# A change to a kernel

A Trainium2 kernel in raw Bass. Each change is traced through the code before it is run; then its result is given, and at the end why.

## The inputs

The reference program's inputs, by name, type and shape:

~~~text
L0_attn_a_hidden_states: float32 [8, 1024, 256]
L0_attn_a_mu_x: float32 [256]
L0_attn_a_W_x1: float32 [160, 256]
L0_attn_a_W_x2: float32 [256, 160]
L0_attn_a_x_bias: float32 [5, 256]
L0_attn_a_W_r: float32 [128, 256]
L0_attn_a_W_k: float32 [128, 256]
L0_attn_a_W_v: float32 [256, 256]
L0_attn_a_W_g: float32 [256, 256]
L0_attn_a_A_w: float32 [64, 256]
L0_attn_a_B_w: float32 [128, 64]
L0_attn_a_b_w: float32 [128]
L0_attn_a_bonus: float32 [4, 32]
L0_attn_a_gn_weight: float32 [256]
L0_attn_a_gn_bias: float32 [256]
L0_attn_a_W_o: float32 [256, 256]
L0_attn_b_Wqkv: float32 [256, 768]
L0_attn_b_bqkv: float32 [768]
L0_attn_b_Wout: float32 [256, 256]
L0_attn_b_bout: float32 [256]
L0_ffn_fast_b: float32 [16, 16]
L0_ffn_w_fc: float32 [1024, 256]
L0_ffn_w_proj: float32 [256, 1024]
L0_ffn_u: float32 [1024, 16]
L0_ffn_v: float32 [16, 256]
L0_ffn_gate: float32 []
~~~

## The kernel

This version passes the check below. Parts that the changes do not touch are left out, as marked.

~~~python
import math
from contextlib import ExitStack
import numpy as np
from concourse import mybir
# ... lines 5 to 10 stand in the diff
P = 128
BATCH, SEQ, DIM = 8, 1024, 256
KT = DIM // P
TOKENS = BATCH * SEQ
BANK = 512
CHUNK = BANK
CT = CHUNK // P
CHUNKS = TOKENS // CHUNK
EPS = 1e-5
HEADS_A, KD, VD, LOWRANK, GATERANK, MIXES = 4, 128, 256, 32, 64, 5
HK, HV = KD // HEADS_A, VD // HEADS_A
SUB = 32
# ... lines 23 to 30 stand in the diff
HEADS, HD, GROUP = 16, 16, 4
GROUPS = HEADS // GROUP
# ... lines 33 to 42 left out
    return [(2 * float(m), 2.0 ** (int(e) - 1)) for m, e in zip(mantissa, exponent)]
def constants():
# ... lines 45 to 54 stand in the diff
    i, j = np.arange(QB)[:, None], q[None, :] // P
    sign, near = np.where(i == j, np.where(i < CT, -1, 1), np.sign(i - j)), np.arange(P)
    c["c_qrows"] = np.concatenate([(picked * (q % P))[1:QB - 1], picked])
    c["c_krows"] = np.ones((STACK - SHIFTROW, SEQ))
    c["c_kbias"] = np.concatenate([-power * sign[1:QB - 1], power * (sign * (q % P) - P * np.abs(i - j))], 1)
    short = np.minimum(0, 2 * (near[None, :] - near[:, None]))
# ... lines 61 to 69 left out
class Ring:
    def __init__(self, places, free):
        self.places, self.free, self.taken, self.at = places, [free] * len(places), 0, {}
    def take(self, name, used_up):
        i = self.taken % len(self.places)
        self.taken += 1
        self.at[name] = self.places[i]
        before, self.free[i] = self.free[i], used_up
        return self.places[i], before
# ... lines 79 to 95 left out
def recurrent_mixer(nc, banks, x_in, x_out, d):
    with nc.cleanup_on_exit(), ExitStack() as ctx:
# ... lines 98 to 104 stand in the diff
        w_r, w_k = sb("w_r", [P, KT, KD]), sb("w_k", [P, KT, KD])
        w_v, w_g, w_o = sb("w_v", [P, KT, VD]), sb("w_g", [P, KT, VD]), sb("w_o", [P, KT, DIM])
        w_a, w_b = sb("w_a", [P, KT, GATERANK]), sb("w_b", [GATERANK, KD])
        b_w, bonus = sb("b_w", [P, 1]), sb("bonus", [P, 1])
        gn_w, gn_b = sb("gn_w", [P, KT]), sb("gn_b", [P, KT])
        v_mean, by_head = sb("v_mean", [P, KT * HEADS_A]), sb("by_head", [P, HEADS_A])
# ... lines 111 to 114 left out
        xn_t = [sb(f"xn_t{i}", [P, KT, 1 + CHUNK]) for i in range(2)]
        deltas = [sb(f"delta{i}", [P, KT, CHUNK]) for i in range(2)]
# ... lines 117 to 119 left out
        gate_low = sb("gate_low", [GATERANK, CHUNK])
        decay = [sb(f"decay{i}", [P, 2 * CHUNK]) for i in range(2)]
        q = [sb(f"q{i}", [P, CHUNK]) for i in range(2)]
        k = [sb(f"k{i}", [P, CHUNK]) for i in range(2)]
        q_up = [[q[i]] + [sb(f"q_up{i}_{l}", [P, CHUNK]) for l in range(1, TREE + 1)] for i in range(2)]
        k_up = [[k[i]] + [sb(f"k_up{i}_{l}", [P, CHUNK]) for l in range(1, TREE + 1)] for i in range(2)]
        offset = np.cumsum([0] + [CHUNK >> l for l in range(TREE + 1)]).tolist()
# ... lines 127 to 133 stand in the diff
        spread_state = [sb(f"spread_state{i}", [P, HEADS_A, HV]) for i in range(2)]
        o_bufs = [sb(f"o{i}", [P, CT, VD]) for i in range(2)]
# ... lines 136 to 142 stand in the diff
        summed, headed = sem("summed"), sem("headed")
        stats_made, moments = sem("stats_made"), sem("moments")
        eps_added, norm_scale = sem("eps_added"), sem("norm_scale")
        xn_made = sem("xn_made")
        xn_turned, xt_made = sem("xn_turned"), sem("xt_made")
        carried = sem("carried")
# ... lines 149 to 155 stand in the diff
        v_ready, v_made = sem("v_ready"), sem("v_made")
# ... lines 157 to 163 stand in the diff
        o_squared, o_power, o_eps, o_rstd = sem("o_squared"), sem("o_power"), sem("o_eps"), sem("o_rstd")
        o_scaled, o_gated = sem("o_scaled"), sem("o_gated")
        o_turned, o_t_made = sem("o_turned"), sem("o_t_made")
        y_ready, y_added = sem("y_ready"), sem("y_added")
        ORDER = (1, 0, 2, 3, 4)
        MIXED = ((0, 0), (1, 0), (0, 1), (1, 1), (2, 0), (3, 0), (2, 1), (3, 1), (4, 0), (4, 1))
        SCALED = [max(i for i, (j, _) in enumerate(MIXED) if j == mix) + 1 for mix in range(MIXES)]
# ... lines 171 to 179 stand in the diff
            names = " ".join("abc"[:len(ap.shape) - 1])
            pairs = ap.rearrange(f"{names} (n two m) -> {names} n two m", two=2, m=1 << l)
            return pairs[:, :, 1, :] if len(ap.shape) == 2 else pairs[:, :, :, 1, :]
# ... lines 183 to 189 left out
        def tensor(pe):
            def normalize(c):
                xt = xn_t[c % 2]
# ... lines 193 to 199 stand in the diff
                            pe.wait_ge(xn_made, 4 * c + i + 1)
                        turn = pe.transpose(b[:, i * P:(i + 1) * P], xn[i][:, kt * P:(kt + 1) * P], ident[:, :])
                    turn.then_inc(xn_turned, 1)
                    if kt == 0:
                        yield
# ... lines 205 to 211 stand in the diff
                    pe.matmul(b[0:rows, :], w_x1[:, 0, m * P:m * P + rows], mixed_x[:, 0, :], start=True, stop=False)
                    pe.matmul(b[0:rows, :], w_x1[:, 1, m * P:m * P + rows], mixed_x[:, 1, :], start=False, stop=True).then_inc(z_ready, 1)
                    yield
            def prepare(c):
                par = c % 2
                z = zs[par]
                def mix_in(turn):
                    for i in (turn, turn + 1):
                        j, kt = MIXED[i]
# ... lines 221 to 241 stand in the diff
                            pe.matmul(out, mix(j)[:, 0, tok:tok + P], w[:, 0, :], start=True, stop=False)
                            last = pe.matmul(out, mix(j)[:, 1, tok:tok + P], w[:, 1, :], start=False, stop=True)
                        last.then_inc(ready, 1)
                        yield
                pe.wait_ge(z_made, 2 * c + 2)
                for turn in (0, 2, 4, 6):
                    mix_in(turn)
                    yield
# ... lines 250 to 256 stand in the diff
                project(w_r, 1, "r", (q_made, c + 1), r_ready)
                yield
                project(w_k, 2, "k", (k_made, c + 1), k_ready)
# ... lines 260 to 268 stand in the diff
                for _ in range(TREE - 4):
                    yield
            def recur(c):
                par = c % 2
                qs, ks = q_up[par], k_up[par]
                for tree in (tree_dve, tree_pool, tree_act):
                    pe.wait_ge(tree, TREE * (c + 1))
                pe.wait_ge(v_made, 2 * c + 2)
# ... lines 277 to 309 stand in the diff
                        r = h * HK
# ... lines 311 to 317 stand in the diff
                        pe.matmul(b[:, 0:VD], qs[TREE][:, tok:tok + P], spread_state[now][:, :, :].rearrange("p h n -> p (h n)"),
                                  start=True, stop=False)
                    pe.wait_ge(near_placed, t + 1)
                    for h in range(HEADS_A):
                        last = pe.matmul(b[:, h * HV:(h + 1) * HV], weights[:, h, :], v[par][:, i, h * HV:(h + 1) * HV],
# ... lines 323 to 332 left out
            def finish(c):
                o = o_bufs[c % 2]
                for _ in range(4):
# ... lines 336 to 342 stand in the diff
                    turn.then_inc(o_turned, 1)
# ... lines 344 to 350 stand in the diff
                    pe.matmul(b[:, 0:DIM], o_t[:, 1, i * P:(i + 1) * P], w_o[:, 1, :], start=False, stop=True).then_inc(y_ready, 1)
                    yield
            pe.wait_ge(first_in, 16 * FIRSTS)
            pe.wait_ge(zeroed, 1)
# ... lines 355 to 358 left out
        def scalar(act):
            def normalize(c):
                xt, z = xn_t[c % 2], zs[c % 2]
                yield
                yield
# ... lines 364 to 373 stand in the diff
                yield
                for m in range(2):
                    act.wait_ge(z_ready, 2 * c + m + 1)
# ... lines 377 to 383 stand in the diff
                    act.wait_ge(o_ready, CT * (c + 1))
                    act.wait_ge(state_made, CT * (c + 1))
            def prepare(c):
                par = c % 2
                dec = decay[par]
                levels = carry(c)
                for _ in range(4):
                    yield
# ... lines 392 to 414 stand in the diff
                for m in range(KT):
# ... lines 416 to 422 stand in the diff
            def carry(c):
                qs, ks = q_up[c % 2], k_up[c % 2]
                act.wait_ge(k_made, c + 1)
                for l in range(TREE):
                    blocks = lambda ap: ap.rearrange("p (n two m) -> p n two m", two=2, m=1 << l)
                    if l:
                        act.wait_ge(tree_dve, TREE * c + l)
                        act.wait_ge(tree_pool, TREE * c + l)
                        act.wait_ge(tree_act, TREE * c + l)
                    act.activation(blocks(qs[l + 1][:, :])[:, :, 0, :], blocks(qs[l][:, :])[:, :, 0, :], ACT.Copy)
                    act.activation(blocks(ks[l + 1][:, :])[:, :, 1, :], blocks(ks[l][:, :])[:, :, 1, :],
                                   ACT.Copy).then_inc(tree_act, 1)
                    yield
            def recur(c):
                par, o = c % 2, o_bufs[c % 2]
# ... lines 438 to 463 stand in the diff
                    if i + 1 < CT:
# ... lines 465 to 468 left out
            def finish(c):
                o = o_bufs[c % 2]
                act.wait_ge(o_made, CT * (c + 1))
# ... lines 472 to 474 left out
                for _ in range(4):
# ... lines 476 to 482 stand in the diff
            act.wait_ge(first_in, 16 * FIRSTS)
            act.wait_ge(zeroed, 1)
# ... lines 485 to 488 left out
        def vector(dve):
            def normalize(c):
                par, x = c % 2, xs[c % X_BUFS]
                xt, delta = xn_t[par], deltas[par]
# ... lines 493 to 506 left out
                for i in range(CT):
                    dve.tensor_scalar(xn[i][:, :], x[:, i, :], mean_var[:, i, 0:1], norm_rstd[:, i:i + 1],
                                      ALU.subtract, ALU.mult).then_inc(xn_made, 1)
                yield
                yield
                yield
# ... lines 513 to 519 stand in the diff
                    dve.wait_ge(z_ready, 2 * c)
                for kt in range(KT):
                    last = dve.scalar_tensor_tensor(out=mixed_x[:, kt, :], in0=delta[:, kt, :], scalar=mu_x[:, kt:kt + 1],
                                                    in1=xt[:, kt, 1:], op0=ALU.mult, op1=ALU.add)
                last.then_inc(mixed_x_made, 1)
                yield
                yield
# ... lines 527 to 541 stand in the diff
                yield
                for _ in range(2):
                    next(levels)
                    yield
# ... lines 546 to 552 stand in the diff
                yield from levels
            def carry(c):
                qs, tots = q_up[c % 2], totals[c % 2]
                dve.wait_ge(q_made, c + 1)
                dve.wait_ge(decay_made, 2 * c + 2)
                if c >= 2:
                    dve.wait_ge(o_ready, CT * (c - 1))
                    dve.wait_ge(state_made, CT * (c - 1))
                for l in range(TREE):
                    blocks = lambda ap: ap.rearrange("p (n two m) -> p n two m", two=2, m=1 << l)
                    tot = tots[l].rearrange("p (n two) -> p n two", two=2)
                    if l:
                        dve.wait_ge(tree_act, TREE * c + l)
                        dve.wait_ge(tree_dve, TREE * c + l)
                    dve.tensor_tensor(blocks(qs[l + 1][:, :])[:, :, 1, :], blocks(qs[l][:, :])[:, :, 1, :],
                                      spread(tot[:, :, 0], 1 << l), ALU.mult)
                    dve.tensor_tensor(tots[l + 1], tot[:, :, 0], tot[:, :, 1], ALU.mult).then_inc(tree_dve, 1)
                    yield
            def recur(c):
                par = c % 2
# ... lines 573 to 596 stand in the diff
                        dve.wait_ge(state_spread, t)
                    if t % QB == 0:
                        dve.tensor_copy(then[:, :], kv[:, 0:HV]).then_inc(state_made, 1)
                    else:
                        dve.scalar_tensor_tensor(out=then[:, :], in0=now[:, :], scalar=totals[par][TREE][:, i:i + 1],
                                                 in1=kv[:, 0:HV], op0=ALU.mult, op1=ALU.add).then_inc(state_made, 1)
# ... lines 603 to 610 left out
            def finish(c):
# ... lines 612 to 615 left out
                dve.tensor_reduce(rstd[:, :], groups(o_sq), axis=AX.X, op=ALU.add).then_inc(o_power, 1)
# ... lines 617 to 619 left out
                dve.tensor_tensor(groups(o[:, :, :]), groups(o[:, :, :]), spread(rstd[:, :], HV), ALU.mult).then_inc(o_scaled, 1)
                for _ in range(4):
# ... lines 622 to 631 stand in the diff
                dve.wait_ge(summed, 1)
                dve.tensor_scalar(v_mean[:, :], v_mean[:, :], 1.0 / HV, None, ALU.mult).then_inc(summed, 1)
                dve.wait_ge(summed, 2)
                dve.tensor_tensor(heads, heads, spread(v_mean[:, :], HV), ALU.subtract).then_inc(readied, 1)
# ... lines 636 to 641 left out
            dve.wait_ge(zeroed, 1)
# ... lines 643 to 646 left out
        def gpsimd(pool):
            def normalize(c):
                xt = xn_t[c % 2]
# ... lines 650 to 652 left out
                pool.tensor_scalar(norm_rstd[:, :], mean_var[:, :, 1], EPS, None, ALU.add).then_inc(eps_added, 1)
                pool.wait_ge(eps_added, c + 1)
                pool.tensor_tensor(norm_rstd[:, :], norm_rstd[:, :], minus_half[:, :], ALU.pow).then_inc(norm_scale, 1)
                yield
# ... lines 657 to 663 stand in the diff
                    pool.wait_ge(xt_made, 2 * c)
                    pool.tensor_copy(xt[:, :, 0:1], xn_t[1 - c % 2][:, :, CHUNK:CHUNK + 1]).then_inc(carried, 1)
                for _ in range(4):
# ... lines 667 to 676 stand in the diff
            def carry(c):
                qs, ks, tots = q_up[c % 2], k_up[c % 2], totals[c % 2]
                pool.wait_ge(k_made, c + 1)
                pool.wait_ge(decay_made, 2 * c + 2)
                if c >= 2:
                    pool.wait_ge(o_ready, CT * (c - 1))
                for l in range(TREE):
                    blocks = lambda ap: ap.rearrange("p (n two m) -> p n two m", two=2, m=1 << l)
                    tot = tots[l].rearrange("p (n two) -> p n two", two=2)
                    if l:
                        pool.wait_ge(tree_act, TREE * c + l)
                        pool.wait_ge(tree_dve, TREE * c + l)
                        pool.wait_ge(tree_pool, TREE * c + l)
# ... lines 690 to 692 left out
                    pool.tensor_tensor(blocks(ks[l + 1][:, :])[:, :, 0, :], blocks(ks[l][:, :])[:, :, 0, :],
                                       spread(tot[:, :, 1], 1 << l), ALU.mult).then_inc(tree_pool, 1)
                    yield
            def recur(c):
                yield
                for i in range(CT):
# ... lines 699 to 701 left out
                    pool.wait_ge(state_made, t + 1)
                    if t:
                        pool.wait_ge(o_ready, t)
                    pool.tensor_tensor(spread_state[(t + 1) % 2][:, :, :], state[(t + 1) % 2][:, :].unsqueeze(1).to_broadcast([P, HEADS_A, HV]),
                                       spread(by_head[:, :], HV), ALU.mult).then_inc(state_spread, 1)
                    yield
            def finish(c):
                yield
                pool.wait_ge(o_power, c + 1)
                pool.tensor_scalar(rstd[:, :], rstd[:, :], 1.0 / HV, EPS, ALU.mult, ALU.add).then_inc(o_eps, 1)
# ... lines 712 to 715 left out
                pool.wait_ge(o_t_made, 2 * c + 2)
                pool.wait_ge(gated, 2 * c + 2)
                pool.tensor_tensor(o_t[:, :, :], o_t[:, :, :], gate[c % 3][:, :, :], ALU.mult).then_inc(o_gated, 1)
# ... lines 719 to 723 left out
            pool.memset(half[:, :], -0.5).then_inc(zeroed, 1)
            pool.wait_ge(zeroed, 1)
# ... lines 726 to 729 left out
        def sync(sp):
# ... lines 731 to 736 left out
            def store(c):
                sp.wait_ge(y_added, CT * (c + 1))
# ... lines 739 to 741 left out
            sp.dma_start(ident[:, :], d["c_ident"]).then_inc(first_in, 16)
            sp.dma_start(mu_x[:, :], d["mu_x"]).then_inc(first_in, 16)
            again = slice((MIXES - 1) * LOWRANK, MIXES * LOWRANK)
            sp.dma_start(w_x1[:, :, 0:MIXES * LOWRANK], tiled(d["W_x1"])).then_inc(first_in, 16)
            sp.dma_start(w_x1[:, :, MIXES * LOWRANK:], tiled(d["W_x1"][:, again])).then_inc(first_in, 16)
# ... lines 747 to 749 left out
            sp.dma_start(w_x2[LOWRANK:2 * LOWRANK, MIXES - 1, :], d["W_x2"][again, :]).then_inc(weights_in, 16)
            sp.dma_start(x_bias[:, :, :], d["x_bias"]).then_inc(weights_in, 16)
# ... lines 752 to 754 left out
            sp.dma_start(b_w[:, :], column(d["b_w"])).then_inc(weights_in, 16)
            sp.dma_start(bonus[:, :], column(d["bonus"].rearrange("h k -> (h k)"))).then_inc(weights_in, 16)
            sp.dma_start(mask[:, :], d["c_mask"]).then_inc(weights_in, 16)
# ... lines 758 to 773 left out
def feed_forward(nc, banks, x_in, x_out, d, tag, prepared):
    with nc.cleanup_on_exit(), ExitStack() as ctx:
        sb = lambda n, s, dt=F32: ctx.enter_context(nc.sbuf_tensor(f"{tag}_{n}", s, dt))
        sem = lambda n: nc.alloc_semaphore(f"{tag}_{n}")
        COPIES = 3
        ROWS = COPIES * SUB
        X_BUFS = 5
        first_use = not prepared
        ident = sb("ident", [P, P])
# ... lines 783 to 788 left out
        if first_use:
            fc, proj = sb("fc", [P, HT, DIM]), sb("proj", [P, KT, HIDDEN])
            u, v, fast_b = sb("u", [P, HT, RANK]), sb("v", [RANK, DIM]), sb("fast_b", [RANK, RANK])
            gate, gate_fc = sb("gate", [P, 1]), sb("gate_fc", [P, HT])
            scale_proj = sb("scale_proj", [P, KT])
            upper, lower = sb("upper", [P, HT]), sb("lower", [P, HT])
# ... lines 795 to 814 left out
        low_ready, low_hi_made, low_made = sem("low_ready"), sem("low_hi_made"), sem("low_made")
        h_ready, relu_made, square_made = sem("h_ready"), sem("relu_made"), sem("square_made")
        r_hi_made, r_lo_made = sem("r_hi_made"), sem("r_lo_made")
        y_ready, y_scaled, y_added = sem("y_ready"), sem("y_scaled"), sem("y_added")
# ... lines 819 to 825 left out
        normal, high, back = ([banks[:, i, :] for i in r] for r in (range(2), range(2, 5), range(5, 8)))
# ... lines 827 to 836 left out
        def tensor(pe):
# ... lines 838 to 897 left out
            def up(c):
                x_hi, x_lo, low = x_hi_bufs[c % 2], x_lo_bufs[c % 2], low_bufs[c % 2]
# ... lines 900 to 910 left out
            def down(c):
                par = c % 2
# ... lines 913 to 932 left out
        def scalar(act):
# ... lines 934 to 944 left out
            def normalize(c):
                x_hi, low = x_hi_bufs[c % 2], low_bufs[c % 2]
# ... lines 947 to 981 left out
        def vector(dve):
# ... lines 983 to 1037 left out
            def normalize(c):
                x, x_hi, x_lo, low = xs[c % X_BUFS], x_hi_bufs[c % 2], x_lo_bufs[c % 2], low_bufs[c % 2]
# ... lines 1040 to 1070 left out
            def up(c):
                par = c % 2
# ... lines 1073 to 1181 left out
def attention(nc, banks, x_in, x_out, d):
    with nc.cleanup_on_exit(), ExitStack() as ctx:
        sb = lambda n, s, dt=F32: ctx.enter_context(nc.sbuf_tensor("b_" + n, s, dt))
        sem = lambda n: nc.alloc_semaphore("b_" + n)
        GW = GROUP * HD
        VW = HD + 1
        SLOT = P // GROUP
        SETS, X_BUFS = 3, 2
        ALL = BATCH * GROUPS
        PAIRS = GROUP // ROWGROUPS
        PARTS = P // STACK
        WIDTH = BANK // 2
        ident, halves = sb("ident", [P, P]), sb("halves", [P, PARTS, P], BF16)
# ... lines 1195 to 1242 left out
        y_ready, y_made, y_added, y_biased = sem("y_ready"), sem("y_made"), sem("y_added"), sem("y_biased")
# ... lines 1244 to 1301 left out
        def tensor(pe):
# ... lines 1303 to 1321 left out
            def make_values(b):
                xn_t = xn_ts[b % 2]
# ... lines 1324 to 1330 left out
            def make_stacks(g):
                b, hg = divmod(g, GROUPS)
                xn_t = xn_ts[b % 2]
# ... lines 1334 to 1365 left out
            def weigh(t, use, kb, part):
# ... lines 1367 to 1371 left out
                for i in range(GROUP):
                    last = pe.matmul(values[i * SLOT:i * SLOT + VW, cols], v[:, kb, hg * GROUP + i, :],
                                     p_t[(2 * t + i % 2) % P_BUFS][:, i // 2, cols], start=kb == 0 and part == 0, stop=kb == QB - 1 and part == 1,
                                     tile_position=(0, i * SLOT))
# ... lines 1376 to 1430 left out
            m, _ = misc.take(("bias",), (bias_made, 1))
# ... lines 1432 to 1436 left out
        def scalar(act):
            def normalize(b):
                xn_t = xn_ts[b % 2]
# ... lines 1440 to 1457 left out
            def make_stacks(g):
                hg = g % GROUPS
                for half in range(HALVES):
# ... lines 1461 to 1467 left out
                    act.activation(qk_hi[:, cols], m, ACT.Identity, bias=b_scaled[:, hg:hg + 1],
                                   scale=scale_qk[:, 0:1]).then_inc(qk_hi_made, 1)
                    act.activation(qk[:, cols], m, ACT.Identity, bias=b_scaled[:, hg:hg + 1],
                                   scale=scale_qk[:, 0:1]).then_inc(qk_made, 1)
# ... lines 1472 to 1600 left out
            dve.tensor_tensor(b_out[:, :], b_out[:, :], misc.at["bias",][:, 0:DIM], ALU.add).then_inc(bias_made, 1)
# ... lines 1602 to 1765 left out
def build(nc, d, out):
    with ExitStack() as ctx:
        banks = ctx.enter_context(nc.psum_tensor("banks", [P, 8, BANK], F32))
# ... lines 1769 to 1800 left out
~~~

## The check

Each version is built for the chip and then run in the instruction-level simulator with its race detector on. The run must end, and the outputs must be finite and agree with the reference within bounds. A version can fail by a data race, a semaphore race, a deadlock, NaN or inf, wrong values, a read of memory that it has not written, or a refusal by the build. The simulator fills memory that was never written with NaN and refuses most reads of bytes that still belong to an earlier tile.

## Change 1, to the kernel above

~~~diff
--- before.py
+++ after.py
@@ -5,6 +5,7 @@
 F32 = mybir.dt.float32
 BF16 = mybir.dt.bfloat16
 F32R = mybir.dt.float32r
+I32 = mybir.dt.int32
 ALU = mybir.AluOpType
 ACT = mybir.ActivationFunctionType
 AX = mybir.AxisListType
@@ -23,8 +24,7 @@
 BLOCK = 64
 NEARBY = 6
 LEVEL = [0] + [BLOCK + l * BLOCK // 2 for l in range(NEARBY)]
-MASKED = LEVEL[NEARBY - 1]
-LEVELS_ADDED = NEARBY - 2
+LEVELS_ADDED = NEARBY - 1
 TREE = 7
 HIDDEN, RANK = 1024, 16
 HT = HIDDEN // P
@@ -45,10 +45,9 @@
     c = {"c_ident": np.eye(P, dtype=np.float32)}
     s, t = np.arange(P)[:, None] % BLOCK, np.arange(BLOCK)[None, :]
     parts = [(s == t) | (s // 2 == t // 2) & (s % 2 == 0) & (t % 2 == 1)]
-    for level in range(1, NEARBY - 1):
+    for level in range(1, NEARBY):
         m = 1 << level
         parts.append(((s // (2 * m) == t // (2 * m)) & (s // m % 2 == 0))[:, t[0] // m % 2 == 1])
-    parts.append(s < BLOCK // 2)
     c["c_mask"] = np.concatenate(parts, 1).astype(np.float32)
     q, power = np.arange(SEQ), np.asarray([power for _, power in slopes()])[:, None, None]
     picked = (q[None, :] // P == np.arange(QB)[:, None]).astype(np.float32)
@@ -98,7 +97,8 @@
         sb = lambda n, s, dt=F32: ctx.enter_context(nc.sbuf_tensor("a_" + n, s, dt))
         sem = lambda n: nc.alloc_semaphore("a_" + n)
         X_BUFS = 5
-        ident, mask = sb("ident", [P, P]), sb("mask", [P, MASKED + 1])
+        ident, mask = sb("ident", [P, P]), sb("mask", [P, LEVEL[NEARBY]])
+        mask_bits = sb("mask_bits", [P, LEVEL[NEARBY]], I32)
         mu_x, x_bias = sb("mu_x", [P, KT]), sb("x_bias", [P, MIXES, KT])
         w_x1 = sb("w_x1", [P, KT, (MIXES + 1) * LOWRANK])
         w_x2 = sb("w_x2", [P, MIXES, DIM])
@@ -127,7 +127,7 @@
         totals = [[decay[i][:, offset[l]:offset[l + 1]] for l in range(TREE + 1)] for i in range(2)]
         v = [sb(f"v{i}", [P, CT, VD]) for i in range(2)]
         gate = [sb(f"gate{i}", [P, KT, CHUNK]) for i in range(3)]
-        masked = [sb(f"masked{i}", [P, HEADS_A, MASKED]) for i in range(2)]
+        masked = [sb(f"masked{i}", [P, HEADS_A, BLOCK]) for i in range(2)]
         pair = [sb(f"pair{i}", [P, HEADS_A, P]) for i in range(2)]
         k_tok = [sb(f"k_tok{i}", [P, P]) for i in range(2)]
         state = [sb(f"state{i}", [P, HV]) for i in range(2)]
@@ -136,7 +136,7 @@
         o_t = sb("o_t", [P, KT, CHUNK])
         o_sq = o_t[:, :, :].rearrange("p k (a n) -> p (k a) n", n=VD)
         rstd, half = sb("rstd", [P, CT * HEADS_A]), sb("half", [P, CT * HEADS_A])
-        products = banks[:, 4:8, :]
+        products = banks[:, 6:8, :].rearrange("p b (h n) -> p (b h) n", h=HEADS_A // 2)
         first_in, weights_in = sem("first_in"), sem("weights_in")
         x_in_sem, x_out_sem = [sem(f"x_in{i}") for i in range(X_BUFS)], [sem(f"x_out{i}") for i in range(X_BUFS)]
         zeroed, readied = sem("zeroed"), sem("readied")
@@ -149,7 +149,7 @@
         delta_made, mixed_x_made = sem("delta_made"), sem("mixed_x_made")
         z_ready, z_made = sem("z_ready"), sem("z_made")
         mu_ready, mu_scaled = sem("mu_ready"), sem("mu_scaled")
-        mix_made = sem("mix_made")
+        first_mixes, last_mixes = sem("first_mixes"), sem("last_mixes")
         low_ready, low_made, w_ready = sem("low_ready"), sem("low_made"), sem("w_ready")
         decay_made = sem("decay_made")
         r_ready, k_ready, q_made, k_made = sem("r_ready"), sem("k_ready"), sem("q_made"), sem("k_made")
@@ -157,7 +157,7 @@
         g_ready, g_tanh, gated = sem("g_ready"), sem("g_tanh"), sem("gated")
         tree_dve, tree_pool, tree_act = sem("tree_dve"), sem("tree_pool"), sem("tree_act")
         multiplied, k_turned = sem("multiplied"), sem("k_turned")
-        masked_made, halves_added, far_placed, k_tok_made = sem("masked_made"), sem("halves_added"), sem("far_placed"), sem("k_tok_made")
+        masked_made, far_placed, k_tok_made = sem("masked_made"), sem("far_placed"), sem("k_tok_made")
         levels_added, near_placed = sem("levels_added"), sem("near_placed")
         state_spread = sem("state_spread")
         kv_ready, state_made, o_ready, o_made = sem("kv_ready"), sem("state_made"), sem("o_ready"), sem("o_made")
@@ -171,9 +171,10 @@
         FIRSTS, WEIGHTS = 4, 6 + 1 + 6 + 4 + 2 * KT
         NORMALIZE, PREPARE, RECUR, FINISH = 7, 14, 8, 12
         Z_ROWS = (P, 2 * LOWRANK)
-        front = Ring([banks[:, 0, :], banks[:, 1, :]], (zeroed, 1))
-        back = Ring([banks[:, 2, :], banks[:, 3, :]], (zeroed, 1))
+        ring = Ring([banks[:, i, :] for i in range(6)], (zeroed, 1))
         mix = lambda j: mixes[j % (MIXES - 1)]
+        def mixed(c, j):
+            return (first_mixes, 2 * c + j + 1) if j < 2 else (last_mixes, 3 * c + j - 1)
         def mix_free(c, j):
             return ((g_ready, 2 * c), (r_ready, c), (k_ready, c), (v_ready, 2 * c), (low_ready, c + 1))[j]
         def upper(ap, l):
@@ -193,7 +194,7 @@
                 yield
                 yield
                 for kt in range(KT):
-                    b, (used, n) = front.take(("xt", c, kt), (xt_made, 2 * c + kt + 1))
+                    b, (used, n) = ring.take(("xt", c, kt), (xt_made, 2 * c + kt + 1))
                     pe.wait_ge(used, n)
                     for i in range(CT):
                         if kt == 0:
@@ -205,7 +206,7 @@
                 yield
                 yield
                 for m in range(2):
-                    b, (used, n) = front.take(("z", c, m), (z_made, 2 * c + m + 1))
+                    b, (used, n) = ring.take(("z", c, m), (z_made, 2 * c + m + 1))
                     pe.wait_ge(used, n)
                     pe.wait_ge(mixed_x_made, c + 1)
                     rows = Z_ROWS[m]
@@ -221,21 +222,21 @@
                         n = ORDER[j]
                         rows = slice((n * LOWRANK + (kt * LOWRANK if n == MIXES - 1 else 0)) % P, None)
                         rows = slice(rows.start, rows.start + LOWRANK)
-                        b, (used, value) = front.take(("mu", c, j, kt), (mu_scaled, 10 * c + i + 1))
+                        b, (used, value) = ring.take(("mu", c, j, kt), (mu_scaled, 10 * c + i + 1))
                         pe.wait_ge(used, value)
                         pe.matmul(b, w_x2[rows, n, kt * P:(kt + 1) * P], z[rows, n * LOWRANK // P, :],
                                   start=True, stop=True, tile_position=(rows.start, 0)).then_inc(mu_ready, 1)
                 def project(w, j, name, used_up, ready, rows=P):
-                    b, (used, n) = front.take((name, c), used_up)
+                    b, (used, n) = ring.take((name, c), used_up)
                     pe.wait_ge(used, n)
-                    pe.wait_ge(mix_made, MIXES * c + j + 1)
+                    pe.wait_ge(*mixed(c, j))
                     pe.matmul(b[0:rows, :], w[:, 0, :], mix(j)[:, 0, :], start=True, stop=False)
                     pe.matmul(b[0:rows, :], w[:, 1, :], mix(j)[:, 1, :], start=False, stop=True).then_inc(ready, 1)
                 def token_major(w, j, name, used_by, ready):
                     for h in range(2):
-                        b, (used, n) = front.take((name, c, h), (used_by, 2 * c + h + 1))
+                        b, (used, n) = ring.take((name, c, h), (used_by, 2 * c + h + 1))
                         pe.wait_ge(used, n)
-                        pe.wait_ge(mix_made, MIXES * c + j + 1)
+                        pe.wait_ge(*mixed(c, j))
                         for i in range(2):
                             tok = (2 * h + i) * P
                             out = b[:, i * VD:(i + 1) * VD]
@@ -250,7 +251,7 @@
                 project(w_a, 0, "low", (low_made, c + 1), low_ready, GATERANK)
                 mix_in(8)
                 yield
-                b, (used, n) = front.take(("w", c), (decay_made, 2 * c + 1))
+                b, (used, n) = ring.take(("w", c), (decay_made, 2 * c + 1))
                 pe.wait_ge(used, n)
                 pe.wait_ge(low_made, c + 1)
                 pe.matmul(b, w_b[:, :], gate_low[:, :], start=True, stop=True).then_inc(w_ready, 1)
@@ -260,9 +261,9 @@
                 yield
                 yield from token_major(w_v, 3, "v", v_made, v_ready)
                 for m in range(KT):
-                    b, (used, n) = front.take(("g", c, m), (gated, 2 * c + m + 1))
+                    b, (used, n) = ring.take(("g", c, m), (gated, 2 * c + m + 1))
                     pe.wait_ge(used, n)
-                    pe.wait_ge(mix_made, MIXES * c + 5)
+                    pe.wait_ge(*mixed(c, 4))
                     pe.matmul(b, w_g[:, 0, m * P:(m + 1) * P], mix(4)[:, 0, :], start=True, stop=False)
                     pe.matmul(b, w_g[:, 1, m * P:(m + 1) * P], mix(4)[:, 1, :], start=False, stop=True).then_inc(g_ready, 1)
                     yield
@@ -277,33 +278,35 @@
                 def pair_products(i):
                     tok, t = i * P, CT * c + i
                     if t:
-                        pe.wait_ge(halves_added, t)
+                        pe.wait_ge(levels_added, LEVELS_ADDED * t)
                         pe.wait_ge(far_placed, t)
-                    for l in range(NEARBY):
-                        kk, qq = ks[l], qs[l]
+                    for heads in ((0, 2), (1, 3)):
+                        for l in range(NEARBY):
+                            for at in range(0, P, BLOCK):
+                                now = slice(tok + at, tok + at + BLOCK)
+                                for h in heads:
+                                    r = slice(h * HK, (h + 1) * HK)
+                                    out, moving = products[at:at + BLOCK, h, LEVEL[l]:LEVEL[l + 1]], qs[l][r, now]
+                                    if l:
+                                        out, moving = out.rearrange("p (n m) -> p n m", m=1 << l), upper(moving, l)
+                                    pe.matmul(out, ks[l][r, now], moving, start=True, stop=True, tile_position=(h * HK, at))
                         for at in range(0, P, BLOCK):
-                            now = slice(tok + at, tok + at + BLOCK)
-                            for h in range(HEADS_A):
+                            late = tok + BLOCK + at // 2
+                            for h in heads:
                                 r = slice(h * HK, (h + 1) * HK)
-                                out, moving = products[at:at + BLOCK, h, LEVEL[l]:LEVEL[l + 1]], qq[r, now]
-                                if l:
-                                    out, moving = out.rearrange("p (n m) -> p n m", m=1 << l), upper(moving, l)
-                                pe.matmul(out, kk[r, now], moving, start=True, stop=True, tile_position=(h * HK, at))
-                    for h in range(HEADS_A):
-                        r = slice(h * HK, (h + 1) * HK)
-                        last = pe.matmul(products[0:BLOCK, h, LEVEL[NEARBY]:LEVEL[NEARBY] + BLOCK],
-                                         ks[NEARBY][r, tok:tok + BLOCK], qs[NEARBY][r, tok + BLOCK:tok + P],
-                                         start=True, stop=True, tile_position=(h * HK, 0))
+                                last = pe.matmul(products[at:at + BLOCK, h, LEVEL[NEARBY]:], ks[NEARBY][r, tok:tok + BLOCK],
+                                                 qs[NEARBY][r, late:late + BLOCK // 2], start=True, stop=True, tile_position=(h * HK, at))
+                        if heads[0] == 0:
+                            b, (used, n) = ring.take(("k", c, i), (k_tok_made, t + 1))
+                            pe.wait_ge(used, n)
+                            pe.transpose(b[:, 0:P], ks[TREE][:, tok:tok + P], ident[:, :]).then_inc(k_turned, 1)
                     last.then_inc(multiplied, 1)
-                    b, (used, n) = back.take(("k", c, i), (k_tok_made, t + 1))
-                    pe.wait_ge(used, n)
-                    pe.transpose(b[:, 0:P], ks[TREE][:, tok:tok + P], ident[:, :]).then_inc(k_turned, 1)
                 def advance(i):
                     tok, t = i * P, CT * c + i
                     fresh = t % QB == 0
                     now = t % 2
                     keys, weights = k_tok[t % 2], pair[t % 2]
-                    b, (used, n) = back.take(("kv", c, i), (state_made, t + 1))
+                    b, (used, n) = ring.take(("kv", c, i), (state_made, t + 1))
                     pe.wait_ge(used, n)
                     pe.wait_ge(k_tok_made, t + 1)
                     for h in range(HEADS_A):
@@ -311,7 +314,7 @@
                         last = pe.matmul(b[r:r + HK, 0:HV], keys[:, r:r + HK], v[par][:, i, h * HV:(h + 1) * HV],
                                          start=True, stop=True, tile_position=(0, r))
                     last.then_inc(kv_ready, 1)
-                    b, (used, n) = back.take(("o", c, i), (o_made, t + 1))
+                    b, (used, n) = ring.take(("o", c, i), (o_made, t + 1))
                     pe.wait_ge(used, n)
                     if not fresh:
                         pe.wait_ge(state_spread, t)
@@ -336,7 +339,7 @@
                     yield
                 pe.wait_ge(o_scaled, c + 1)
                 for kt in range(KT):
-                    b, (used, n) = back.take(("o_t", c, kt), (o_t_made, 2 * c + kt + 1))
+                    b, (used, n) = ring.take(("o_t", c, kt), (o_t_made, 2 * c + kt + 1))
                     pe.wait_ge(used, n)
                     for i in range(CT):
                         turn = pe.transpose(b[:, i * P:(i + 1) * P], o[:, i, kt * P:(kt + 1) * P], ident[:, :])
@@ -344,7 +347,7 @@
                 for _ in range(3):
                     yield
                 for i in range(CT):
-                    b, (used, n) = back.take(("y", c, i), (y_added, 4 * c + i + 1))
+                    b, (used, n) = ring.take(("y", c, i), (y_added, 4 * c + i + 1))
                     pe.wait_ge(used, n)
                     pe.wait_ge(o_gated, c + 1)
                     pe.matmul(b[:, 0:DIM], o_t[:, 0, i * P:(i + 1) * P], w_o[:, 0, :], start=True, stop=False)
@@ -364,10 +367,11 @@
                 for kt in range(KT):
                     act.wait_ge(xn_turned, 2 * c + kt + 1)
                     if c >= 2:
-                        act.wait_ge(mix_made, MIXES * (c - 1))
+                        act.wait_ge(*mixed(c - 2, 1))
+                        act.wait_ge(*mixed(c - 2, 4))
                     if c >= 1:
                         act.wait_ge(carried, c)
-                    act.activation(xt[:, kt, 1:], front.at["xt", c, kt], ACT.Copy).then_inc(xt_made, 1)
+                    act.activation(xt[:, kt, 1:], ring.at["xt", c, kt], ACT.Copy).then_inc(xt_made, 1)
                     if kt == 0:
                         yield
                 yield
@@ -377,7 +381,7 @@
                     if c >= 2:
                         act.wait_ge(mu_ready, 10 * (c - 1))
                     rows = Z_ROWS[m]
-                    act.activation(z[0:rows, m, :], front.at["z", c, m][0:rows, :], ACT.Tanh).then_inc(z_made, 1)
+                    act.activation(z[0:rows, m, :], ring.at["z", c, m][0:rows, :], ACT.Tanh).then_inc(z_made, 1)
                     yield
             def used_up(c):
                 if c >= 0:
@@ -392,23 +396,23 @@
                 act.wait_ge(low_ready, c + 1)
                 if c >= 1:
                     act.wait_ge(w_ready, c)
-                act.activation(gate_low[:, :], front.at["low", c][0:GATERANK, :], ACT.Tanh).then_inc(low_made, 1)
+                act.activation(gate_low[:, :], ring.at["low", c][0:GATERANK, :], ACT.Tanh).then_inc(low_made, 1)
                 yield
                 act.wait_ge(w_ready, c + 1)
                 used_up(c - 2)
-                act.activation(dec[:, 0:CHUNK], front.at["w", c], ACT.Exp, bias=b_w[:, 0:1]).then_inc(decay_made, 1)
+                act.activation(dec[:, 0:CHUNK], ring.at["w", c], ACT.Exp, bias=b_w[:, 0:1]).then_inc(decay_made, 1)
                 act.wait_ge(decay_made, 2 * c + 1)
                 act.activation(dec[:, 0:CHUNK], dec[:, 0:CHUNK], ACT.Exp, scale=-1.0).then_inc(decay_made, 1)
                 act.wait_ge(r_ready, c + 1)
-                act.activation(q[par][:, :], front.at["r", c], ACT.Copy).then_inc(q_made, 1)
+                act.activation(q[par][:, :], ring.at["r", c], ACT.Copy).then_inc(q_made, 1)
                 yield
                 act.wait_ge(k_ready, c + 1)
-                act.activation(k[par][:, :], front.at["k", c], ACT.Copy).then_inc(k_made, 1)
+                act.activation(k[par][:, :], ring.at["k", c], ACT.Copy).then_inc(k_made, 1)
                 yield
                 for h in range(2):
                     two = slice(2 * h, 2 * h + 2)
                     act.wait_ge(v_ready, 2 * c + h + 1)
-                    act.activation(v[par][:, two, :], front.at["v", c, h].rearrange("p (t n) -> p t n", t=2),
+                    act.activation(v[par][:, two, :], ring.at["v", c, h].rearrange("p (t n) -> p t n", t=2),
                                    ACT.Copy).then_inc(v_made, 1)
                     next(levels)
                     yield
@@ -416,7 +420,7 @@
                     act.wait_ge(g_ready, 2 * c + m + 1)
                     if c >= 3:
                         act.wait_ge(o_gated, c - 2)
-                    act.activation(gate[c % 3][:, m, :], front.at["g", c, m], ACT.Tanh, scale=0.5).then_inc(g_tanh, 1)
+                    act.activation(gate[c % 3][:, m, :], ring.at["g", c, m], ACT.Tanh, scale=0.5).then_inc(g_tanh, 1)
                     next(levels)
                     yield
                 yield from levels
@@ -438,26 +442,27 @@
                 def pair_products(i):
                     t = CT * c + i
                     weights, near = pair[t % 2], masked[t % 2]
-                    act.wait_ge(halves_added, t + 1)
+                    act.wait_ge(levels_added, LEVELS_ADDED * (t + 1))
                     if t >= 2:
                         act.wait_ge(o_ready, t - 1)
-                    act.activation(weights[0:BLOCK, :, BLOCK:P], products[0:BLOCK, :, LEVEL[NEARBY]:LEVEL[NEARBY] + BLOCK],
-                                   ACT.Copy).then_inc(far_placed, 1)
+                    for at in range(0, P, BLOCK):
+                        late = BLOCK + at // 2
+                        last = act.activation(weights[0:BLOCK, :, late:late + BLOCK // 2], products[at:at + BLOCK, :, LEVEL[NEARBY]:], ACT.Copy)
+                    last.then_inc(far_placed, 1)
                     act.wait_ge(k_turned, t + 1)
                     if t >= 2:
                         act.wait_ge(kv_ready, t - 1)
-                    act.activation(k_tok[t % 2][:, :], back.at["k", c, i][:, 0:P], ACT.Copy).then_inc(k_tok_made, 1)
-                    act.wait_ge(levels_added, LEVELS_ADDED * (t + 1))
+                    act.activation(k_tok[t % 2][:, :], ring.at["k", c, i][:, 0:P], ACT.Copy).then_inc(k_tok_made, 1)
                     for at in range(0, P, BLOCK):
                         rows = slice(at, at + BLOCK)
-                        last = act.activation(weights[rows, :, rows], near[rows, :, 0:BLOCK], ACT.Copy)
+                        last = act.activation(weights[rows, :, rows], near[rows, :, :], ACT.Copy)
                     last.then_inc(near_placed, 1)
                 def advance(i):
                     t = CT * c + i
                     act.wait_ge(o_ready, t + 1)
                     if c >= 2:
                         act.wait_ge(o_turned, 2 * (c - 1))
-                    act.activation(o[:, i, :], back.at["o", c, i][:, 0:VD], ACT.Copy).then_inc(o_made, 1)
+                    act.activation(o[:, i, :], ring.at["o", c, i][:, 0:VD], ACT.Copy).then_inc(o_made, 1)
                 pair_products(0)
                 yield
                 for i in range(CT):
@@ -476,7 +481,7 @@
                     yield
                 for kt in range(KT):
                     act.wait_ge(o_turned, 2 * c + kt + 1)
-                    act.activation(o_t[:, kt, :], back.at["o_t", c, kt], ACT.Identity, scale=gn_w[:, kt:kt + 1],
+                    act.activation(o_t[:, kt, :], ring.at["o_t", c, kt], ACT.Identity, scale=gn_w[:, kt:kt + 1],
                                    bias=gn_b[:, kt:kt + 1]).then_inc(o_t_made, 1)
                 for _ in range(FINISH - 4):
                     yield
@@ -513,7 +518,8 @@
                 dve.wait_ge(xt_made, 2 * c + 2)
                 dve.wait_ge(carried, c + 1)
                 if c >= 2:
-                    dve.wait_ge(mix_made, MIXES * (c - 1))
+                    dve.wait_ge(*mixed(c - 2, 1))
+                    dve.wait_ge(*mixed(c - 2, 4))
                 dve.tensor_tensor(delta[:, :, :], xt[:, :, 0:CHUNK], xt[:, :, 1:], ALU.subtract).then_inc(delta_made, 1)
                 dve.wait_ge(delta_made, c + 1)
                 if c:
@@ -527,15 +533,19 @@
                 yield
             def prepare(c):
                 par = c % 2
-                delta = deltas[par]
+                xt, delta = xn_t[par], deltas[par]
                 levels = carry(c)
                 for i, (j, kt) in enumerate(MIXED):
                     n, (used, value) = ORDER[j], mix_free(c, j)
                     if kt == 0 and value:
                         dve.wait_ge(used, value)
                     dve.wait_ge(mu_ready, 10 * c + i + 1)
-                    dve.scalar_tensor_tensor(out=mix(j)[:, kt, :], in0=front.at["mu", c, j, kt], scalar=x_bias[:, n, kt:kt + 1],
+                    dve.scalar_tensor_tensor(out=mix(j)[:, kt, :], in0=ring.at["mu", c, j, kt], scalar=x_bias[:, n, kt:kt + 1],
                                              in1=delta[:, kt, :], op0=ALU.add, op1=ALU.mult).then_inc(mu_scaled, 1)
+                    if i == 3:
+                        for own in range(2):
+                            dve.wait_ge(mu_scaled, 10 * c + SCALED[own])
+                            dve.tensor_tensor(mix(own)[:, :, :], mix(own)[:, :, :], xt[:, :, 1:], ALU.add).then_inc(first_mixes, 1)
                     if i % 2:
                         yield
                 yield
@@ -546,7 +556,7 @@
                 for m in range(KT):
                     out = gate[c % 3][:, m, :]
                     dve.wait_ge(g_tanh, 2 * c + m + 1)
-                    dve.scalar_tensor_tensor(out=out, in0=out, scalar=1.0, in1=front.at["g", c, m],
+                    dve.scalar_tensor_tensor(out=out, in0=out, scalar=1.0, in1=ring.at["g", c, m],
                                              op0=ALU.add, op1=ALU.mult).then_inc(gated, 1)
                     next(levels)
                     yield
@@ -573,24 +583,22 @@
                 def pair_products(i):
                     t = CT * c + i
                     near = masked[t % 2]
-                    sums = near[:, :, 0:BLOCK]
-                    level = lambda ap, l: ap[:, :, LEVEL[l]:LEVEL[l + 1]].rearrange("p h (n m) -> p h n m", m=1 << l)
+                    level = lambda ap, l: ap[:, LEVEL[l]:LEVEL[l + 1]].rearrange("p (n m) -> p n m", m=1 << l)
                     dve.wait_ge(multiplied, t + 1)
                     if t >= 2:
                         dve.wait_ge(near_placed, t - 1)
-                    dve.tensor_tensor(near[:, :, :], products[:, :, 0:MASKED],
-                                      mask[:, 0:MASKED].unsqueeze(1).to_broadcast([P, HEADS_A, MASKED]), ALU.mult).then_inc(masked_made, 1)
+                    dve.tensor_tensor(near[:, :, :], products[:, :, 0:BLOCK],
+                                      mask[:, 0:BLOCK].unsqueeze(1).to_broadcast([P, HEADS_A, BLOCK]), ALU.mult).then_inc(masked_made, 1)
                     dve.wait_ge(masked_made, t + 1)
-                    dve.scalar_tensor_tensor(out=upper(sums, NEARBY - 1), in0=level(products, NEARBY - 1), scalar=mask[:, MASKED:MASKED + 1],
-                                             in1=upper(sums, NEARBY - 1), op0=ALU.mult, op1=ALU.add).then_inc(halves_added, 1)
-                    dve.wait_ge(halves_added, t + 1)
-                    for l in range(1, NEARBY - 1):
+                    for l in range(1, NEARBY):
+                        picked = level(mask_bits, l).unsqueeze(1).to_broadcast([P, HEADS_A, BLOCK >> (l + 1), 1 << l])
+                        moved = products[:, :, LEVEL[l]:LEVEL[l + 1]].rearrange("p h (n m) -> p h n m", m=1 << l)
                         if l > 1:
                             dve.wait_ge(levels_added, LEVELS_ADDED * t + l - 1)
-                        dve.tensor_tensor(upper(sums, l), upper(sums, l), level(near, l), ALU.add).then_inc(levels_added, 1)
+                        dve.copy_predicated(upper(near[:, :, :], l), picked, moved).then_inc(levels_added, 1)
                 def advance(i):
                     t = CT * c + i
-                    now, then, kv = state[t % 2], state[(t + 1) % 2], back.at["kv", c, i]
+                    now, then, kv = state[t % 2], state[(t + 1) % 2], ring.at["kv", c, i]
                     dve.wait_ge(kv_ready, t + 1)
                     if t:
                         dve.wait_ge(state_made, t)
@@ -622,10 +630,11 @@
                     yield
                 for i in range(CT):
                     dve.wait_ge(y_ready, CT * c + i + 1)
-                    dve.tensor_tensor(x[:, i, :], x[:, i, :], back.at["y", c, i][:, 0:DIM], ALU.add).then_inc(y_added, 1)
+                    dve.tensor_tensor(x[:, i, :], x[:, i, :], ring.at["y", c, i][:, 0:DIM], ALU.add).then_inc(y_added, 1)
                     yield
             def get_ready():
                 heads = w_v[:, :, :].rearrange("p k (h n) -> p (k h) n", n=HV)
+                dve.tensor_copy(mask_bits[:, :], mask[:, :])
                 dve.tensor_reduce(v_mean[:, :], heads, axis=AX.X, op=ALU.add).then_inc(summed, 1)
                 dve.tensor_scalar(gn_w[:, :], gn_w[:, :], 0.5, None, ALU.mult)
                 dve.tensor_scalar(gn_b[:, :], gn_b[:, :], 0.5, None, ALU.mult)
@@ -657,7 +666,8 @@
                 yield
                 yield
                 if c >= 2:
-                    pool.wait_ge(mix_made, MIXES * (c - 1))
+                    pool.wait_ge(*mixed(c - 2, 1))
+                    pool.wait_ge(*mixed(c - 2, 4))
                 if c % (SEQ // CHUNK) == 0:
                     pool.memset(xt[:, :, 0:1], 0.0).then_inc(carried, 1)
                 else:
@@ -667,10 +677,11 @@
                     yield
             def prepare(c):
                 xt, levels = xn_t[c % 2], carry(c)
-                yield
-                for j in range(MIXES):
+                for _ in range(3):
+                    yield
+                for j in range(2, MIXES):
                     pool.wait_ge(mu_scaled, 10 * c + SCALED[j])
-                    pool.tensor_tensor(mix(j)[:, :, :], mix(j)[:, :, :], xt[:, :, 1:], ALU.add).then_inc(mix_made, 1)
+                    pool.tensor_tensor(mix(j)[:, :, :], mix(j)[:, :, :], xt[:, :, 1:], ALU.add).then_inc(last_mixes, 1)
                     yield
                 yield
                 yield from levels
~~~

### Trace

1. Hunks in order.
- `I32` added; `MASKED` removed; `LEVELS_ADDED` goes from 4 to 5.
- `c_mask` gains a level-5 part of 32 columns and loses the single column: 64+5·32 = 224 = `LEVEL[6]`.
- `mask` is [128,224]; new `mask_bits` is I32; `masked` shrinks to [128,4,64].
- `products` moves to banks 6:8 as [128,4,256].
- `mix_made` splits into `first_mixes` and `last_mixes`; `halves_added` is removed.
- `front` and `back` merge into `ring` over banks 0..5.
- PE `pair_products` runs heads (0,2), the k transpose, then heads (1,3); the far product is split in two.
- ACT copies the far product in two halves and waits on `levels_added`.
- DVE adds mixes 0 and 1, uses `copy_predicated` for levels 1..5, and fills `mask_bits` in `get_ready`.
- Pool adds mixes 2..4 only.

2. Layout of `products`. The rearrange has b=2, h=2, n=256. Heads 0 and 1 lie in bank 6 (columns 0..255 and 256..511); heads 2 and 3 lie in bank 7. `LEVEL` = [0,64,96,128,160,192,224]. The far part `LEVEL[NEARBY]:` is 224..255, 32 columns, and the moving operand `late:late+32` has 32 columns. For at=0, late is tok+64; for at=64, tok+96. Shapes agree. Every matmul has start=True and stop=True, so nothing accumulates. Cleared written-bits leave the data in place.

3. Row tiles per bank. `tile_position=(h * HK, at)` with HK=32 puts head h in row tile 32h. Previously each head had its own bank (4+h). Now bank 6 takes row tiles 0 and 32, and bank 7 takes 64 and 96. The Trainium skill (PSUM — Partial Sum Buffer) states that different row tiles may not access one bank at the same time, and that software must synchronise them. It also reports collisions measured for such writes.
- In pass (0,2), head 0 writes bank 6 and head 2 writes bank 7, so there is no conflict inside the pass.
- The last writes of pass (0,2) are the far matmuls, ending at at=64: head 0 into bank 6, partitions 64..127; head 2 into bank 7.
- The first writes of pass (1,3) are l=0, at=0 (head 1, bank 6, partitions 0..63), then at=64 (partitions 64..127).
- So row tile 0 and row tile 32 meet in the same bank and quadrants.

4. What separates the two passes? Between them stand `pe.wait_ge(used, n)` and `pe.transpose(b[:, 0:P], ks[TREE][:, tok:tok + P], ident[:, :])`. The wait concerns a ring bank's earlier consumer, not the pass-(0,2) matmuls. No semaphore from head 0's matmuls is awaited.
- The transpose uses all 128 rows and columns, in a different tiling mode from the 32-row tiles.
- The Trainium skill (TensorE: Matmul & The Clock Gate) says matmuls start and end in program order, and weight loads overlap running matmuls only when the row group differs.
- A full-array instruction shares row groups with every tile. Head 1's load therefore cannot overlap the transpose, and the transpose's own load conflicts with head 0's row group.
- That gives a physical separation. Whether the detector accepts it in place of a semaphore, the Trainium skill does not say. The point stays open as a risk, not a demonstrated fault.
- Between tile t's pass (1,3) and tile t+1's pass (0,2) stand `levels_added` ≥ 5t and `far_placed` ≥ t, both downstream of `multiplied`. That boundary is closed.

5. PSUM readers of banks 6 and 7. DVE reads after `multiplied` ≥ t+1, which sits on the last matmul of pass (1,3). ACT waits for `levels_added` ≥ 5(t+1), when DVE's fifth `copy_predicated` is done, so the two engines never overlap there. At t=0 ACT waits for 5, at t=63 for 320. PE's next write waits for both, and DVE's next read follows that write.

6. ACT far copy. For at=64 the input is partitions 64..127 and the output is `weights[0:64, :, 96:128]`. Both start on quadrant boundaries. Both PE halves use the stationary `ks[6][r, tok:tok+64]`, so row s of either half is key s. Together columns 64..127 are covered as before. The removed wait on `levels_added` before the near copy is now met earlier on the same queue.

7. `copy_predicated` values. At level l the mask selects pairs in the same 2m block, with s in the lower half and t in the upper half. Each pair s<t belongs to exactly one level. Level 0 wrote product×0 elsewhere, so overwriting equals the old addition.
- Level 5 gives `(s // 64 == t // 64) & (s // 32 % 2 == 0)`, that is s<32, the old column.
- Shapes for l=1: out [128,4,16,2], predicate [128,4,16,2], data the same. For l=5: [128,4,1,32].
- One operand is in PSUM, the predicate is an integer type, and all start at partition 0.
- Each write is chained: `masked_made` ≥ t+1, then `levels_added` ≥ 5t+l−1.

8. `mask_bits`. The copy is first in `get_ready` and carries no increment. The following reduce increments `summed`, and `dve.wait_ge(summed, 1)` follows on the same in-order queue, long before the first read in `recur`. The wait on `weights_in` ahead of `get_ready` is in left-out lines; `w_v`, read on the next line, needs the same loads. The number of DMAs is unchanged, so `WEIGHTS` stands.

9. Mix counts. `SCALED` = [3,4,7,8,10]. `mixed(0,0)` = (first,1), `mixed(0,1)` = (first,2), `mixed(0,2..4)` = (last,1..3); at c=15, (first,32) and (last,48).
- DVE adds at i==3, after `mu_scaled` ≥ 10c+3 and 10c+4, its own increments; `xt` was covered by `xt_made` in normalize.
- Each semaphore has one incrementing engine.
- Overwrites of `xt` and `delta` wait for both last readers.
- mix(4) aliases mix(0) and is guarded by `low_ready` ≥ c+1.
- Pool's yields: before 1+5+1, now 3+3+1, equal.

10. Ring deadlock. A take waits on the consumer of the take six earlier.
- Consumers of xt, z, mu, low, r, k, v, kv, o and o_t need only the PE writes just issued and older events.
- `("w")` frees at `decay_made` 2c+1, and `("g")` at `gated` on DVE after ACT.
- `("k", c, i)` frees only after ACT passes `levels_added` 5(t+1), which needs `multiplied` at the end of the same `pair_products`; no take lies between.
- `("y")` frees right after its matmul.
- A cycle would need a consumer queued behind work that depends on a PE step six takes later. The interleaving driver is left out. The yields are unchanged, and six slots are looser than two within a stage, but stages now share slots, so a small risk remains.

11. Space. SBUF: `mask_bits` adds 896 bytes, `masked` frees 2·4·128·4 = 4096. PSUM still uses 8 banks.

12. Weighing. No fault certain on every schedule was found. The riskiest new access is head 1's first write into bank 6 after head 0's last, from another row tile. The full-array `pe.transpose` placed between the passes is the line that closes it, if the detector honours it; otherwise a bank conflict comes first. Below that rank a build refusal of the 4-D broadcast predicate and a cross-stage ring deadlock. The forecast is a pass, with the bank conflict as the main alternative.

Verdict before the run: it passes the check (chance of passing: 57 in 100).

### Result

The version failed with a data race.

~~~text
PsumBankConflict: PSUM bank conflict (core 0): PE WRITE(banks) and the earlier PE WRITE(banks) both use PSUM bank 6, partitions 0-31, and nothing orders them: the earlier instruction is PE instruction #80 and engine PE is only synchronized with PE instructions through #53. PSUM collision: two Tensor Engine matmuls from different row tiles (stationary operands at SBUF partitions 0 and 32, tiling mode 32x64) write the same PSUM bank quadrant (partitions 0-63 and 0-63) without ordering. The PE array runs different row tiles of one tiling mode concurrently; on trn2 this is NRT error 1004 (PSUM_COLLISION) at 4 or more fp32 columns per matmul and silently wrong sums at 1-2 columns.
Prior Instruction I-189 :  PE Matmult out=[dt.float32@banks_set+3296:[[4096, 64], [1, 32]]] in=[dt.float32@a_q_up0_6_set+64:[[512, 32], [1, 32]], dt.float32@a_k_up0_6_set:[[512, 32], [1, 64]]] start_tensor_calc=True stop_tensor_calc=True tile_size=(32, 64) tile_position=(0, 0) 
Current Instruction I-195 :  PE Matmult out=[dt.float32@banks_set+3328:[[4096, 64], [1, 64]]] in=[dt.float32@a_q0_set+16384:[[512, 32], [1, 64]], dt.float32@a_k0_set+16384:[[512, 32], [1, 64]]] start_tensor_calc=True stop_tensor_calc=True tile_size=(32, 64) tile_position=(32, 0) 
~~~

## Trying a fix

Steps 3 and 4 saw the two row tiles meet but left it open whether the transpose separates them; the message says it does not. The prior output offset, 3296 = 6*512 + 224, is head 0's far product; the current one, 3328 = 6*512 + 256, is head 1's level 0. Both lie in bank 6, from row tiles 0 and 32. The prior matmul is #80, while PE is synchronized only through #53. The new `products` line put two heads in one bank. A repair needs a completion wait between the passes. `k_turned` reaches t + 1 at the transpose, issued after every head 0 and 2 matmul, so PE waiting for it there also covers heads 2 and 3 in bank 7. Tile boundaries already wait for `levels_added` and `far_placed`.

~~~diff
--- before.py
+++ after.py
@@ -301,4 +301,5 @@
                             pe.wait_ge(used, n)
                             pe.transpose(b[:, 0:P], ks[TREE][:, tok:tok + P], ident[:, :]).then_inc(k_turned, 1)
+                            pe.wait_ge(k_turned, t + 1)
                     last.then_inc(multiplied, 1)
                 def advance(i):
~~~

PE matmuls complete in program order, so the transpose's increment covers the whole pass for heads 0 and 2 before head 1 or 3 writes. The count is one per tile, already issued when the wait starts, so no deadlock comes from it, and no buffer grows. The remaining risk is a second fault behind the first: a ring cycle across stages, or the predicated copy. The build got past its broadcast predicate, so a pass is likely. Chance of passing: 87 in 100.

The patched version passed the check.

The patched version passed, which confirms that the reported pair lacked a completion wait; it was not run on a chip. The patch cures the fault and keeps the shared banks and both passes. PE now also waits for the transpose itself. An increment on the last matmul of heads 0 and 2, awaited by PE before heads 1 and 3, would do as well. "the message says it does not" is a reading of "nothing orders them", and is no measurement of the transpose on the chip.

## Why change 1 failed

The Trainium skill (PSUM — Partial Sum Buffer) and the message give the deciding rule: matmuls of different row tiles of one tiling mode may not write one bank quadrant at once, and software must order them. Before the change, `products = banks[:, 4:8, :]` gave each head its own bank. An actual overlap of these two matmuls raises an error on the chip; whether the transpose alone prevents it there was not run. The predicate and ring lines stand unchanged in the patched version.

The trace in hindsight. Step 3 found the shared bank; step 4 let it go with "That gives a physical separation", and step 12 called the transpose "the line that closes it". The assumption was that program order plus a full-array instruction equals waiting for completion. It rested on weight loads overlapping "only when the row group differs", but the same page also lets a load into the background weight buffer be pulled ahead.

Step 4 itself recorded "No semaphore from head 0's matmuls is awaited". Set against the rule in step 3, that was the finding, already at t = 0, so step 12's "No fault certain on every schedule was found" is false for this check.

Step 4's values at the tile boundary are one short: before tile t+1, PE waits for `levels_added` ≥ 5(t+1) and `far_placed` ≥ t+1, so that boundary is closed as it says. Step 11 leaves out that `mask` grows from 193 to 224 columns, 124 bytes more. The counts in steps 2, 5 and 9 hold.

To carry over. When a change packs outputs of different PE row tiles of one tiling mode into one PSUM bank, look for an explicit drain on PE between them, or for an increment on the earlier tile's last matmul, or on a later PE instruction that completes after it, and a PE wait on it, direct or through another engine's increment that itself waited for it, before the next tile's first write to that bank and quadrant. An unrelated PE instruction in between, with no wait for its completion, is not such a wait.
